# A change to a kernel

A Trainium2 kernel in Tile for eight cores. Each change is traced through the code before it is run; then its result is given, and at the end why.

## The inputs

From the reference program:

~~~python
kernel_name = 'mk_conv_attn_hybrid_d2_conv_nchw384_2a8d00'
~~~

The reference program's inputs, by name, type and shape, before any split over the cores:

~~~text
x: bfloat16 [8, 384, 32, 32]
L0_conv_qkv_w: bfloat16 [384, 1152]
L0_conv_qkv_b: bfloat16 [1152]
L0_conv_proj_w: bfloat16 [384, 384]
L0_conv_proj_b: bfloat16 [384]
L0_conv_mlp_w1: bfloat16 [2, 192]
L0_conv_mlp_b1: bfloat16 [192]
L0_conv_mlp_w2: bfloat16 [192, 8]
L0_conv_mlp_b2: bfloat16 [8]
L1_attn_qkv_w: bfloat16 [1152, 384]
L1_attn_proj_w: bfloat16 [384, 384]
L1_attn_proj_b: bfloat16 [384]
L1_ffn_W1: bfloat16 [1536, 384]
L1_ffn_b1: bfloat16 [1536]
L1_ffn_W2: bfloat16 [384, 1536]
L1_ffn_b2: bfloat16 [384]
~~~

## The kernel

This version passes the check below. Parts that the changes do not touch are left out, as marked.

~~~python
import math
from collections import deque
from contextlib import ExitStack
import numpy as np
import ml_dtypes
import concourse.bass as bass
import concourse.tile as tile
from concourse import mybir
from concourse.libnrt import PhysicalAddress
from concourse.replica_groups import get_dma_mask_from_physical, logical_to_physical_core_id
F32 = mybir.dt.float32
BF = mybir.dt.bfloat16
ALU = mybir.AluOpType
ACTF = mybir.ActivationFunctionType
AX = mybir.AxisListType
L = 128.0 - 1e-5
HOT = {(0, 1, 3), (1, 1, 2)}
BIG = 2.0**100
def input_shard_spec():
    return {"x": (("core_a", "core_b", "hbm"), None, None, None)}
def _consts():
    c = {}
    A = np.zeros((128, 3, 32), np.float32)
    AT = np.zeros((32, 3, 128), np.float32)
# ... lines 25 to 35 left out
    M = np.full((128, 2), BIG, np.float32)
# ... lines 37 to 55 left out
PE, ACT, DVE, POOL, SP = (
# ... lines 57 to 62 left out
OFF = dict(
    E=0, hid=32, xb=48, xg=54, xgr=150.25, grid=60, tabS=68, wqp=76.5, wq0=82.5, hold=32,
# ... lines 65 to 69 left out
LIVE = {"t2", "rt2", "y1", "F2", "ymx", "ymn", "gathA", "gathB", "y2", "res", "t2L"}
SAFE = dict(
# ... lines 72 to 76 left out
class Aside:
    def __init__(self, nc, scratch):
        self.nc, self.scratch = nc, scratch
    def _sbuf(self, x):
        if not isinstance(x, bass.AP) or x.tensor.space != bass.MemoryType.PSUM:
            return x
        t = self._view(x)
        self.nc.scalar.activation(t, x, ACTF.Copy)
        return t
    def _view(self, x):
        t = self.scratch()[0 : x.shape[0], 0 : math.prod(x.shape[1:])]
        return t.rearrange("p (a b) -> p a b", b=x.shape[2]) if len(x.shape) == 3 else t
    def scalar_tensor_tensor(self, out, in0, scalar, in1, op0, op1):
        t = self._view(in0)
        self.tensor_scalar(t, in0, scalar, None, op0=op0)
        self.tensor_tensor(out, t, in1, op=op1)
    def __getattr__(self, op):
        if op in ("bn_stats", "bn_aggr", "tensor_reduce", "reciprocal"):
            return getattr(self.nc.vector, op)
        def run(out, *a, **k):
            if "accum_out" in k:
                return getattr(self.nc.vector, op)(out, *a, **k)
            return getattr(self.nc.gpsimd, op)(out, *(self._sbuf(x) for x in a), **k)
        return run
def kernel(tc: tile.TileContext, ins: dict, outs: list) -> None:
    nc = tc.nc
    out = outs[0]
    V, S, P, T = nc.vector, nc.scalar, nc.gpsimd, nc.tensor
    es = ExitStack()
    AR = es.enter_context(tc.tile_pool(name="arena", bufs=1))
    K = es.enter_context(tc.tile_pool(name="keep", bufs=1))
    W = es.enter_context(tc.tile_pool(name="work", bufs=2))
    PT = es.enter_context(tc.tile_pool(name="pt", bufs=8))
    dram = es.enter_context(tc.tile_pool(name="dram", bufs=1, space=bass.MemoryType.DRAM))
    psS = es.enter_context(tc.tile_pool(name="psS", bufs=2, space=bass.MemoryType.PSUM))
    psA = es.enter_context(tc.tile_pool(name="psA", bufs=2, space=bass.MemoryType.PSUM))
    psM = es.enter_context(tc.tile_pool(name="psM", bufs=2, space=bass.MemoryType.PSUM))
    cache, mode = {}, []
    def big(nm, shape, dt):
        key = nm if nm in LIVE or not mode else "safe_" + nm
        if key not in cache:
            cache[key] = AR.tile(shape, dt, name=key, offset=int((OFF if key == nm else SAFE)[nm] * 1024))
        return cache[key]
    def keep(shape, dt, name):
        if name not in cache:
            cache[name] = K.tile(shape, dt, name=name)
        return cache[name]
    def wf():
        return W.tile([128, 512], F32, name="wf", tag="wf", bufs=4)
    def wb():
        return W.tile([128, 512], BF, name="wb", tag="wb", bufs=8)
    def pm_():
        return psM.tile([128, 512], F32, name="pm")
    cf, cb, cg = _consts()
    def const(nm, arr, dt, eng):
        if dt == BF:
            arr = arr.astype(ml_dtypes.bfloat16)
        h = nc.inline_tensor(np.ascontiguousarray(arr))
        t = big(nm, list(arr.shape), dt) if nm in OFF else keep(list(arr.shape), dt, name="c_" + nm)
        eng.dma_start(out=t[:], in_=h[:, :])
        return t
# ... lines 138 to 142 left out
    def body(safe):
        V = Aside(nc, wf) if safe else nc.vector
# ... lines 145 to 155 left out
        for ct in range(3):
            nc.sync.dma_start(out=wq0[:, ct, :], in_=ins["L0_conv_qkv_w"].rearrange("(t p) o -> p t o", p=128)[:, ct, :])
        cA = const("A", cf["A"], F32, nc.gpsimd)
        cAT = const("AT", cf["AT"], F32, nc.gpsimd)
        w2p = keep([128, 2, 32], BF, name="w2p")
        V.memset(w2p[:], 0.0)
# ... lines 162 to 170 left out
        V.memset(bq[:], 0.0)
        qkb = ins["L0_conv_qkv_b"]
        for h in range(2):
            nc.gpsimd.dma_start(
                out=bq[64 * h : 64 * h + 48, :], in_=qkb[0:768].rearrange("(j h d) -> d h j", h=2, d=48)[:, h, :]
            )
        cB = const("B", cb, BF, nc.sync)
        eye, cen = cB[:, 0:128], cB[:, 128:256]
        i8 = cB[:, 256:288].rearrange("p (t r) -> p t r", r=8)
        t8 = cB[:, 288:800].rearrange("p (t r) -> p t r", r=128)
        G1, G2 = cB[:, 800:860], cB[:, 860:875]
        bv = keep([128, 3], BF, name="bv")
        w1n = big("w1n", [128, 9, 384], BF)
        nc.sync.dma_start(out=w1n[:], in_=ins["L1_attn_qkv_w"].rearrange("(t p) c -> p t c", p=128))
        wp0n = big("wp0n", [128, 3, 384], BF)
        nc.sync.dma_start(out=wp0n[:], in_=ins["L0_conv_proj_w"].rearrange("(t p) c -> p t c", p=128))
        nc.sync.dma_start(out=bv[:], in_=qkb[768:1152].rearrange("(t p) -> p t", p=128))
        bp0 = keep([128, 3], BF, name="bp0")
        nc.sync.dma_start(out=bp0[:], in_=ins["L0_conv_proj_b"].rearrange("(t p) -> p t", p=128))
        mhalf = keep([128, 4], F32, name="mhalf")
        P.memset(mhalf[:], -0.5)
        wqp = big("wqp", [128, 3, 8, 2, 64], BF)
        P.memset(wqp[:], 0.0)
        V1 = big("V1", [128, 8, 6, 65], BF)
        P.memset(V1[:, :, :, 64:65], 1.0)
        def warm(n):
            for _ in range(n):
                ps = pm_()
                T.matmul(ps[:], eye, cB[:, 288:800], start=True, stop=True)
        hid = big("hid", [128, 6 * 1008], BF)
        def hidden(k):
            ps = psS.tile([128, 2, 512], F32, name="ps")
            for q in range(2):
                if k < 4:
                    m0 = (2 * k + q) * 504
                    T.matmul(ps[:, q, 0:504], w1m[:, 0:128], grid[:, m0 : m0 + 504], start=True, stop=True)
                else:
                    for r in range(2):
                        m0 = r * 2016 + (2 * (k - 4) + q) * 504
                        T.matmul(
                            ps[64 * r : 64 * r + 64, q, 0:504], w1m[:, 128:192], grid[:, m0 : m0 + 504], start=True, stop=True
                        )
            S.activation(
                hid[:, k * 1008 : k * 1008 + 1008].rearrange("p (q n) -> p q n", q=2),
                ps[:, :, 0:504],
                ACTF.Gelu,
                scale=1.0 / 31.0,
            )
        w1rs = keep([128, 9], F32, name="w1rs")
        def rowsum(j):
            jk = wb()
            V.tensor_scalar(
                jk[:, 0:384], w1n[:, j, :], -1.0 / 384, None, op0=ALU.mult, op1=ALU.add, accum_out=w1rs[:, j : j + 1]
            )
        st = keep([128, 3, 2, 6], F32, name="st")
        mv = keep([128, 3, 2], F32, name="mv")
        ms = keep([128, 3], F32, name="ms")
        for ct in range(3):
            for hf in range(2):
                V.bn_stats(st[:, ct, hf, :], xb[:, ct, hf * 512 : hf * 512 + 512])
            V.bn_aggr(mv[:, ct, :], st[:, ct, :, :])
        V.tensor_tensor(ms[:], mv[:, :, 0], mv[:, :, 0], op=ALU.mult)
        for k in range(5):
            hidden(k)
        pg = pm_()
        for ct in range(3):
            T.matmul(pg[0:32, 0:2], cA[:, ct * 32 : ct * 32 + 32], mv[:, ct, :], start=ct == 0, stop=False)
        for ct in range(3):
            T.matmul(pg[0:32, 1:2], cA[:, ct * 32 : ct * 32 + 32], ms[:, ct : ct + 1], start=False, stop=ct == 2)
        hidden(5)
        gt = keep([32, 3], F32, name="gt")
        V.tensor_copy(gt[:, 1:2], pg[0:32, 0:1])
        V.scalar_tensor_tensor(gt[:, 2:3], gt[:, 1:2], gt[:, 1:2], pg[0:32, 1:2], op0=ALU.mult, op1=ALU.subtract)
        V.tensor_scalar(gt[:, 2:3], gt[:, 2:3], -1.0, 0.0, op0=ALU.mult, op1=ALU.max)
        V.tensor_scalar(gt[:, 2:3], gt[:, 2:3], 1e-5, None, op0=ALU.add)
        P.tensor_tensor(gt[:, 0:1], gt[:, 2:3], mhalf[0:32, 0:1], op=ALU.pow)
        V.scalar_tensor_tensor(gt[:, 1:2], gt[:, 1:2], -1.0, gt[:, 0:1], op0=ALU.mult, op1=ALU.mult)
        for ct in range(3):
            V.tensor_copy(wqp[:, ct, :, :, 0:48], wq0[:, ct, 0:768].rearrange("p (j h d) -> p j h d", h=2, d=48))
        tabS = big("tabS", [128, 1008], BF)
        ps = psS.tile([128, 2, 512], F32, name="ps")
        for q in range(2):
            for g in range(4):
                m0 = (2 * g + q) * 504
                T.matmul(ps[32 * g : 32 * g + 32, q, 0:504], w2p[:, 0, :], hid[:, m0 : m0 + 504], start=True, stop=False)
            for g in range(4):
                r, c0 = g // 2, 4032 + ((2 * g + q) % 4) * 504
                rr = slice(64 * r, 64 * r + 64)
                T.matmul(ps[32 * g : 32 * g + 32, q, 0:504], w2p[rr, 1, :], hid[rr, c0 : c0 + 504], start=False, stop=True)
            if q == 0:
                pg2 = pm_()
                for ct in range(3):
                    T.matmul(pg2[:, 2 * ct : 2 * ct + 2], cAT[:, ct * 128 : ct * 128 + 128], gt[:, 0:2], start=True, stop=True)
        S.preload_act_table_set("natural_log_exp_and_others")
        S.activation(
            tabS[:].rearrange("p (q n) -> p q n", q=2),
            ps[:, :, 0:504],
            ACTF.Identity if safe else ACTF.Exp,
            bias=b2m[:, 0:1],
        )
        tab = cache.setdefault("tab", None) or dram.tile([8, 4032], BF, name="tab")
        cache["tab"] = tab
        for g in range(4):
            nc.sync.dma_start(out=tab[:, g * 1008 : g * 1008 + 1008], in_=tabS[32 * g : 32 * g + 8, :])
        E = big("E", [128, 8, 2048], BF)
        tap = tab[:]
        for h in range(8):
            for a in range(4):
                nc.sync.dma_start(
                    out=E[32 * a : 32 * a + 32, h, 0:2044],
                    in_=bass.AP(tap.tensor, tap.offset + h * 4032 + 3 - a, [[64, 32], [1, 2044]]),
                )
        E4 = E[:].rearrange("p h (x u) -> p h x u", u=64)
        sc = keep([128, 3, 2], F32, name="sc")
        V.tensor_copy(sc[:], pg2[:, 0:6].rearrange("p (t k) -> p t k", k=2))
        xg = big("xg", [128, 3, 1024], BF)
        xgr = big("xgr", [128, 3, 1024], BF)
        for ct in range(3):
            V.tensor_scalar(xg[:, ct, :], xb[:, ct, :], sc[:, ct, 0:1], sc[:, ct, 1:2], op0=ALU.mult, op1=ALU.add)
        for ct in range(3):
            src = xb[:, ct, :].rearrange("p (y x) -> p y x", x=32)[:, :, ::-1]
            dst = xgr[:, ct, :].rearrange("p (y x) -> p y x", x=32)
            (P if ct == 2 else V).tensor_scalar(dst, src, sc[:, ct, 0:1], sc[:, ct, 1:2], op0=ALU.mult, op1=ALU.add)
        qT = big("qT", [128, 4, 1024], BF)
        kT = big("kT", [128, 4, 1024], BF)
        V0 = big("V0", [128, 8, 8, 49], BF)
        V.memset(V0[:, :, :, 48:49], 1.0)
        def l0_qk(j, hf, eng="v"):
            ps = pm_()
            for ct in range(3):
                T.matmul(
                    ps[:],
                    wqp[:, ct, j, :, :].rearrange("p h d -> p (h d)"),
                    (xg if j < 4 else xgr)[:, ct, hf * 512 : hf * 512 + 512],
                    start=ct == 0,
                    stop=ct == 2,
                )
            if eng == "s":
                if j >= 4:
                    dst, src = kT[:, j - 4, hf * 512 : hf * 512 + 512], ps[:]
                else:
                    dst = qT[:, j, :].rearrange("p (x y) -> p y x", y=32)[:, hf * 16 : hf * 16 + 16, :]
                    src = ps[:].rearrange("p (y x) -> p y x", x=32)
                S.activation(dst, src, ACTF.Identity, bias=bq[:, j : j + 1])
            elif j < 4:
                dst = qT[:, j, :].rearrange("p (x y) -> p y x", y=32)[:, hf * 16 : hf * 16 + 16, :]
                V.tensor_scalar(dst, ps[:].rearrange("p (y x) -> p y x", x=32), bq[:, j : j + 1], None, op0=ALU.add)
            else:
                V.tensor_scalar(kT[:, j - 4, hf * 512 : hf * 512 + 512], ps[:], bq[:, j : j + 1], None, op0=ALU.add)
        def l0_v(kt, eng="v"):
            ps = pm_()
            for ct in range(3):
                T.matmul(
                    ps[:, 0:384], xgr[:, ct, kt * 128 : kt * 128 + 128], wq0[:, ct, 768:1152], start=ct == 0, stop=ct == 2
                )
            src = ps[:, 0:384].rearrange("p (h d) -> p h d", d=48)
            if eng == "v":
                V.tensor_copy(V0[:, kt, :, 0:48], src)
            else:
                S.activation(V0[:, kt, :, 0:48], src, ACTF.Copy)
        l0_qk(0, 0)
        l0_qk(0, 1, "s")
        l0_qk(4, 0)
        cM = const("M", cf["M"], F32, nc.sync)
        vecs = keep([128, 24], BF, name="vecs")
        vecf = keep([128, 24], F32, name="vecf")
        nc.sync.dma_start(out=vecs[:, 0:3], in_=ins["L1_attn_proj_b"].rearrange("(t p) -> p t", p=128))
        nc.sync.dma_start(out=vecs[:, 3:15], in_=ins["L1_ffn_b1"].rearrange("(t p) -> p t", p=128))
        nc.sync.dma_start(out=vecs[:, 15:18], in_=ins["L1_ffn_b2"].rearrange("(t p) -> p t", p=128))
        bp1f, fb1f, fb2f = vecf[:, 0:3], vecf[:, 3:15], vecf[:, 15:18]
        ones = keep([128, 128], BF, name="ones")
        b2r = keep([128, 384], BF, name="b2r")
        P.memset(b2r[:], 0.0)
# ... lines 344 to 355 left out
        def late_x():
            pb = pm_()
            for ct in range(3):
                for k in range(3):
                    T.matmul(
                        pb[:, ct : ct + 1], wp0n[:, k, ct * 128 : ct * 128 + 128], bv[:, k : k + 1], start=k == 0, stop=k == 2
                    )
            V.tensor_tensor(bp0f[:], pb[:, 0:3], bp0[:], op=ALU.add)
        w1T = big("w1T", [128, 3, 1152], BF)
        wp1T = big("wp1T", [128, 3, 384], BF)
        def l1_weights():
            rs = w1rs
            for j0 in range(0, 9, 3):
                def red(j0=j0):
                    for j in range(j0, j0 + 3):
                        P.tensor_scalar(w1n[:, j, :], w1n[:, j, :], 1.0, rs[:, j : j + 1], op0=ALU.mult, op1=ALU.add)
                yield red
            for j0 in range(0, 9, 3):
                for ct in range(3):
                    def tr(j0=j0, ct=ct):
                        ps = pm_()
                        for j in range(j0, j0 + 3):
                            T.matmul(
                                ps[:, (j - j0) * 128 : (j - j0) * 128 + 128],
                                w1n[:, j, ct * 128 : ct * 128 + 128],
                                cen if j < 6 else eye,
                                start=True,
                                stop=True,
                            )
                        V.tensor_copy(w1T[:, ct, j0 * 128 : j0 * 128 + 384], ps[:, 0:384])
                    yield tr
            def turned():
                nc.sync.dma_start_transpose(out=wp1T[:], in_=ins["L1_attn_proj_w"][:, :])
# ... lines 389 to 398 left out
        class Block:
            def __init__(self, l, hf, p):
                self.l, self.hf, self.p = l, hf, p
                self.hs = slice(hf * 512, hf * 512 + 512)
                self.pt = {}
            def scores(self, kt, dst=None):
                k, q, o = (kT, qT, 0) if self.l == 0 else (qk1, qk1, 3)
                ps = psS.tile([128, 2, 512], F32, name="ps")
                for h in range(2):
                    r = slice(64 * h, 64 * h + 64)
                    T.matmul(
                        ps[:, h, :], k[r, o + self.p, kt * 128 : kt * 128 + 128], q[r, self.p, self.hs], start=True, stop=True
                    )
                pt = PT.tile([128, 2, 512], BF, name="pt", tag="pt", bufs=8) if dst is None else dst
                S.activation(pt[:], ps[:], ACTF.Exp, scale=s0 if self.l == 0 else 0.125)
                self.pt[kt] = pt
            def emult(self, kt, eng):
                off = 28 - 4 * kt
                pt = self.pt[kt][:].rearrange("p h (x y) -> p h x y", y=32)
                eng.tensor_tensor(
                    pt,
                    pt,
                    E4[:, 2 * self.p : 2 * self.p + 2, self.hf * 16 : self.hf * 16 + 16, off : off + 32],
                    op=ALU.mult,
                )
            def pv(self, kt, head=None):
                pt = self.pt[kt]
                if kt == 0 and head is None:
                    n = 1 if self.l == 0 else 2
                    self.acc = [psA.tile([128, 512], F32, name="acc") for r in range(n)]
                for h in range(2) if head is None else (head,):
                    for c in range(4):
# ... lines 431 to 437 left out
                        T.matmul(
                            o, pt[:, h, c * 128 : c * 128 + 128], v, start=kt == 0 and first, stop=kt == 7 and last
                        )
            def exact(self):
                k, q, o = (kT, qT, 0) if self.l == 0 else (qk1, qk1, 3)
                n = 1 if self.l == 0 else 2
                self.acc = [psA.tile([128, 512], F32, name="acc") for r in range(n)]
                M, mb, dg = (big(nm, [128, w], F32) for nm, w in (("sM", 512), ("smb", 512), ("sdg", 128)))
                lg = y1[:].rearrange("p o n -> p (o n)").bitcast(F32)
                for h in range(2):
                    r = slice(64 * h, 64 * h + 64)
                    for kt in range(8):
                        ps = psS.tile([128, 2, 512], F32, name="ps")
                        T.matmul(
                            ps[:, 0, :],
                            k[r, o + self.p, kt * 128 : kt * 128 + 128],
                            q[r, self.p, self.hs],
                            start=True,
                            stop=True,
                        )
                        tq = lg[:, kt * 512 : kt * 512 + 512]
# ... lines 459 to 468 left out
                    nc.vector.tensor_reduce(M[:], lg[:, 0:4096].rearrange("p (k q) -> p q k", q=512), axis=AX.X, op=ALU.max)
                    ps = pm_()
                    for c in range(4):
                        T.transpose(ps[:, c * 128 : c * 128 + 128], M[:, c * 128 : c * 128 + 128], eyef[:])
                    mx = W.tile([128, 4], F32, name="mx")
                    nc.vector.tensor_reduce(mx[:], ps[:].rearrange("p (c q) -> p c q", q=128), axis=AX.X, op=ALU.max)
                    ps = pm_()
                    for c in range(4):
                        P.tensor_scalar(dg[:], eyef[:], mx[:, c : c + 1], -1.0, op0=ALU.mult, op1=ALU.mult)
                        T.matmul(ps[:, c * 128 : c * 128 + 128], onesf[:], dg[:], start=True, stop=True)
                    nc.vector.tensor_copy(mb[:], ps[:])
                    for kt in range(8):
                        tq = lg[:, kt * 512 : kt * 512 + 512]
                        P.tensor_tensor(tq, tq, mb[:], op=ALU.add)
                        pt = PT.tile([128, 2, 512], BF, name="pt", tag="pt", bufs=8)
# ... lines 484 to 489 left out
                if self.l == 0:
                    a = self.acc[0][:, 0:392].rearrange("p (h c e) -> p h c e", h=2, e=49)
                    V.reciprocal(rc, a[:, :, :, 48])
                    V.tensor_tensor(
                        OT0[:, self.hf, :, self.p * 96 : self.p * 96 + 96].rearrange("p c (h d) -> p h c d", h=2),
                        a[:, :, :, 0:48],
                        rc.rearrange("p (h c) -> p h c", h=2).unsqueeze(3).to_broadcast([128, 2, 4, 48]),
                        op=ALU.mult,
                    )
                else:
                    for h in range(2):
                        a = self.acc[h][:, 0:260].rearrange("p (c e) -> p c e", e=65)
                        V.reciprocal(rc[:, 4 * h : 4 * h + 4], a[:, :, 64])
                        c0 = (2 * self.p + h) * 64
                        V.tensor_tensor(
                            OT1[:, self.hf, :, c0 : c0 + 64],
                            a[:, :, 0:64],
                            rc[:, 4 * h : 4 * h + 4].unsqueeze(2).to_broadcast([128, 4, 64]),
                            op=ALU.mult,
                        )
        def flip(l, hf, ct, eng="v"):
            OT, O = (OT0, O0) if l == 0 else (OT1, O1)
            ps = pm_()
            for c in range(4):
                T.matmul(
                    ps[:, c * 128 : c * 128 + 128], OT[:, hf, c, ct * 128 : ct * 128 + 128], eye, start=True, stop=True
                )
            if eng == "v":
                V.tensor_copy(O[:, ct, hf * 512 : hf * 512 + 512], ps[:])
            else:
                S.activation(O[:, ct, hf * 512 : hf * 512 + 512], ps[:], ACTF.Copy)
        chain, quick, back, aside = deque(), deque(), [], []
        def drive(steps, pvs, post, rate):
            n, done, i, mul, last = len(steps), 0, 0, 0, 0
            when = {}
            while i < n or done < len(pvs) or chain or quick:
                if i < n:
                    b, kt, dst = steps[i]
                    b.scores(kt, dst)
                    if b.l == 1:
                        when[id(b), kt] = i
                served = 0
                for _ in range(2):
                    if done < len(pvs):
                        b, kt, lag = pvs[done]
                        if (id(b), kt) in when and when[id(b), kt] + lag <= i:
                            b.pv(kt)
                            done += 1
                            served += 1
                            if kt == 7:
                                b.finish()
                                key = (b.l, b.hf, b.p)
                                for q, (gap, f) in enumerate(post.get(key, [])):
                                    if len(post[key]) == 1:
                                        quick.append((i + 2, f))
                                    else:
                                        chain.append((i + (0 if key in HOT else 2) if q == 0 else 0, gap, f))
                                if key == (1, 1, 2):
                                    tail.append(True)
                                    late = [t for t in chain if t[2] in ffn_first]
                                    rest = [(0, t[1], t[2]) for t in chain if t[2] not in ffn_first]
                                    chain.clear()
                                    chain.extend(rest[:7] + [(0, 0, t[2]) for t in late] + rest[7:])
                                if b.l == 1:
                                    break
                busy = served == 2 and i > 64
                while quick and quick[0][0] <= i:
                    quick.popleft()[1]()
                    busy = True
                for _ in range(rate(i)):
                    if chain and chain[0][0] <= i and last + chain[0][1] <= i:
                        chain.popleft()[2]()
                        last = i
                        busy = True
                while aside and aside[0][0] <= i:
                    aside.pop(0)[1]()
                live = [t for t in back if t[0] <= i]
                need = 0
                for j, t in enumerate(live):
                    need = max(need, -(-(j + 1) // max(1, t[1] - i)))
                if i < n and not busy and need == 0:
                    warm(1)
                for t in live[:need]:
                    t[2]()
                    back.remove(t)
                for _ in range(2):
                    if mul < i and mul < n and steps[mul][0].l == 0 and i >= 5:
                        b, kt, _ = steps[mul]
                        b.emult(kt, P if mul % 4 == 1 and (mul < 34 or 48 < mul < 58) else V)
                        when[id(b), kt] = i
                        mul += 1
                i += 1
        def l0_proj(hf, ct):
            hs = slice(hf * 512, hf * 512 + 512)
            ps = pm_()
            for k in range(3):
                T.matmul(ps[:], wp0n[:, k, ct * 128 : ct * 128 + 128], O0[:, k, hs], start=k == 0, stop=k == 2)
            xv = xb[:, ct, :].rearrange("p (y x) -> p x y", x=32)[:, hf * 16 : hf * 16 + 16, :]
            pv = ps[:].rearrange("p (x y) -> p x y", y=32)
            V.scalar_tensor_tensor(
                t1[:, ct, hs].rearrange("p (x y) -> p x y", y=32), pv, bp0f[:, ct : ct + 1], xv, op0=ALU.add, op1=ALU.add
            )
            P.tensor_copy(t1b[:, ct, hs], t1[:, ct, hs])
            if hf == 0 or ct == 2:
                for c in range(3) if hf == 1 else (ct,):
                    P.tensor_tensor(tsq[:, c, hs], t1b[:, c, hs], t1b[:, c, hs], op=ALU.mult)
        def l1_qk(hf, js, fast):
            hs = slice(hf * 512, hf * 512 + 512)
            n = len(js)
            raws, sqs = [], []
            for j in js:
                def mm(j=j):
                    ps = pm_()
                    for ct in range(3):
                        T.matmul(ps[:], w1T[:, ct, j * 128 : j * 128 + 128], t1b[:, ct, hs], start=ct == 0, stop=ct == 2)
                    raw, sq = wb(), wb()
                    V.tensor_copy(raw[:], ps[:])
                    if fast:
                        S.activation(sq[:], ps[:], ACTF.Square)
                    else:
                        V.tensor_tensor(sq[:], raw[:], raw[:], op=ALU.mult)
                    raws.append(raw)
                    sqs.append(sq)
                yield mm
            rt = []
            def nrm():
                r = W.tile([8, 512], BF, name="r8", bufs=2)
                rt.append(r)
                ps = pm_()
                for i in range(n):
                    T.matmul(ps[0 : 2 * n, :], i8[:, i, 0 : 2 * n], sqs[i][:], start=i == 0, stop=i == n - 1)
                ln = W.tile([8, 512], F32, name="ln8", bufs=1)
                S.activation(ln[0 : 2 * n, :], ps[0 : 2 * n, :], ACTF.Ln)
                S.activation(r[0 : 2 * n, :], ln[0 : 2 * n, :], ACTF.Exp, bias=cb63[0 : 2 * n, 0:1], scale=-0.5)
            yield nrm
            for i, j in enumerate(js):
                def ap(i=i, j=j):
                    bc = pm_()
                    T.matmul(bc[:], t8[0 : 2 * n, i, :], rt[0][0 : 2 * n, :], start=True, stop=True)
                    V.tensor_tensor(qk1[:, j, hs], raws[i][:], bc[:], op=ALU.mult)
                yield ap
        def l1_v(hf):
            rt = []
            def stats():
                r1 = W.tile([128, 4], F32, name="r1", bufs=2)
                rt.append(r1)
                ps = pm_()
                for k in range(4):
                    ks = slice((4 * hf + k) * 128, (4 * hf + k) * 128 + 128)
                    for q, src in enumerate((t1b, tsq)):
                        for ct in range(3):
                            T.matmul(
                                ps[:, 2 * k + q : 2 * k + q + 1], src[:, ct, ks], ones[:, 0:1], start=ct == 0, stop=ct == 2
                            )
                mm = W.tile([128, 4, 2], F32, name="mm")
                V.tensor_scalar(mm[:], ps[:, 0:8].rearrange("p (k q) -> p k q", q=2), 1.0 / 384, None, op0=ALU.mult)
                vr = W.tile([128, 4], F32, name="vr")
                V.tensor_tensor(vr[:], mm[:, :, 0], mm[:, :, 0], op=ALU.mult)
                V.tensor_tensor(vr[:], mm[:, :, 1], vr[:], op=ALU.subtract)
                V.tensor_scalar(vr[:], vr[:], 0.0, None, op0=ALU.max)
                S.activation(vr[:], vr[:], ACTF.Ln, bias=epst[:, 0:1])
                S.activation(r1[:], vr[:], ACTF.Exp, scale=-0.5)
            yield stats
            for k in range(4):
                def vk(k=k):
                    kt = 4 * hf + k
                    ps = pm_()
                    for ct in range(3):
                        T.matmul(
# ... lines 659 to 671 left out
                yield vk
        def mk(f, *a):
            return lambda: f(*a)
        t2 = big("t2", [128, 3, 1024], F32)
# ... lines 676 to 678 left out
        def l1_proj(hf, ct):
            hs = slice(hf * 512, hf * 512 + 512)
            ps = pm_()
            for p in range(3):
                T.matmul(ps[:], wp1T[:, p, ct * 128 : ct * 128 + 128], O1[:, p, hs], start=p == 0, stop=p == 2)
            V.scalar_tensor_tensor(t2[:, ct, hs], ps[:], bp1f[:, ct : ct + 1], t1[:, ct, hs], op0=ALU.add, op1=ALU.add)
            if hf == 0:
                P.tensor_copy(t2b[:, ct, hs], t2[:, ct, hs])
                V.tensor_tensor(tsq2[:, ct, hs], t2b[:, ct, hs], t2b[:, ct, hs], op=ALU.mult)
            else:
                S.activation(t2b[:, ct, hs], t2[:, ct, hs], ACTF.Copy)
                S.activation(tsq2[:, ct, hs], t2[:, ct, hs], ACTF.Square)
        def ln2(hf):
# ... lines 692 to 694 left out
            def a():
                mn, rr, vr = wf(), wf(), wf()
                st2.extend((mn, rr, vr))
                pmn = pm_()
                for ct in range(3):
                    T.matmul(pmn[:], ones[:], t2b[:, ct, hs], start=ct == 0, stop=ct == 2)
                if hf == 0:
                    V.tensor_scalar(mn[:], pmn[:], 1.0 / 384, None, op0=ALU.mult)
                else:
                    S.activation(mn[:], pmn[:], ACTF.Copy, scale=1.0 / 384)
                psq = pm_()
                for ct in range(3):
                    T.matmul(psq[:], ones[:], tsq2[:, ct, hs], start=ct == 0, stop=ct == 2)
# ... lines 708 to 713 left out
                for ct in range(3):
                    (P if hf == 0 or ct == 2 else V).tensor_tensor(df[:, ct, :], t2[:, ct, hs], mn[:], op=ALU.subtract)
            def root():
                rr, vr = st2[1:3]
                S.activation(vr[:], vr[:], ACTF.Ln, bias=epst[:, 0:1])
                S.activation(rr[:], vr[:], ACTF.Exp, scale=-0.5)
# ... lines 720 to 722 left out
                def b(ct=ct):
                    V.tensor_tensor(u[:, ct, hs], df[:, ct, :], st2[1][:], op=ALU.mult)
# ... lines 725 to 727 left out
        def ffn_weights():
            f1n = big("f1n", [128, 12, 384], BF)
            nc.sync.dma_start(out=f1n[:], in_=ins["L1_ffn_W1"].rearrange("(t p) c -> p t c", p=128))
            f2n = big("f2n", [128, 3, 1536], BF)
            nc.sync.dma_start(out=f2n[:], in_=ins["L1_ffn_W2"].rearrange("(t p) c -> p t c", p=128))
            for wn, nt, nf, G, dst, gs, no, nm in (
                (f1n, 12, 384, G1, F1, 307, 1536, "1"),
                (f2n, 3, 1536, G2, F2, 76, 384, "2"),
            ):
                gm = keep([128, 5], F32, name="gm" + nm)
                gb = keep([128, 5], F32, name="wm" + nm)
                def mean(wn=wn, gm=gm, nt=nt, nf=nf, G=G):
                    ps = pm_()
                    pieces = [(k, f) for k in range(nt) for f in range(0, nf, 128)]
                    for i, (k, f) in enumerate(pieces):
                        T.matmul(
                            ps[:, 0:5],
                            wn[:, k, f : f + 128],
                            G[:, 5 * k : 5 * k + 5],
                            start=i == 0,
                            stop=i == len(pieces) - 1,
                        )
                    V.tensor_copy(gm[:], ps[:, 0:5])
                def bcast(gm=gm, gb=gb, cnt=gs * nf):
                    ps = pm_()
                    T.matmul(ps[:, 0:5], onesf[:], gm[:], start=True, stop=True)
                    V.tensor_scalar(gb[:], ps[:, 0:5], -BIG / cnt, None, op0=ALU.mult)
                def turned(dst=dst, nm=nm):
                    nc.sync.dma_start_transpose(out=dst[:], in_=ins["L1_ffn_W" + nm][:, :])
                yield turned
                yield mean
                yield bcast
                for g in range(5):
                    def dif(g=g, dst=dst, gb=gb, gs=gs, no=no):
                        w = dst[:, :, g * gs : g * gs + gs]
                        P.tensor_scalar(w, w, BIG, gb[:, g : g + 1], op0=ALU.mult, op1=ALU.add)
                        if g == 0:
                            P.memset(dst[:, :, 5 * gs : no], 0.0)
                    yield dif
                for c0 in range(3):
                    def clip(c0=c0, dst=dst):
                        w = dst[:].rearrange("p c o -> p (c o)")[:, c0 * 1536 : c0 * 1536 + 1536]
                        V.tensor_scalar(w, w, 1.0, -1.0, op0=ALU.min, op1=ALU.max)
                    yield clip
        y1 = big("y1", [128, 12, 1024], BF)
        y1m = keep([128, 26], F32, name="y1m")
        P.memset(y1m[:], 0.0)
        ymx = big("ymx", [128, 512], BF)
        ymn = big("ymn", [128, 512], BF)
        tail, owed = [], []
        def ymset():
            P.memset(ymx[:], 0.0)
            P.memset(ymn[:], 0.0)
        def ffn1(hf, o):
            hs = slice(hf * 512, hf * 512 + 512)
            ps = pm_()
            for ct in range(3):
                T.matmul(ps[:], F1[:, ct, o * 128 : o * 128 + 128], u[:, ct, hs], start=ct == 0, stop=ct == 2)
            if safe:
                S.activation(y1[:, o, hs], ps[:], ACTF.Identity, bias=fb1f[:, o : o + 1])
                return
            if hf == 0 and not tail:
                V.tensor_scalar(
                    y1[:, o, hs],
                    ps[:],
                    fb1f[:, o : o + 1],
                    None,
                    op0=ALU.add,
                    op1=ALU.max,
                    accum_out=y1m[:, 12 * hf + o : 12 * hf + o + 1],
                )
            else:
                S.activation(y1[:, o, hs], ps[:], ACTF.Identity, bias=fb1f[:, o : o + 1])
                owed.append(y1[:, o, hs])
                while owed and hf == 1:
                    y = owed.pop(0)
                    V.tensor_tensor(ymx[:], ymx[:], y, op=ALU.max)
                    V.tensor_tensor(ymn[:], ymn[:], y, op=ALU.min)
                return
            V.tensor_tensor(ymn[:], ymn[:], y1[:, o, hs], op=ALU.min)
        back.append((0, 3, mk(l0_qk, 4, 1, "s")))
        for kt in range(8):
            back.append((0, kt // 2 + 6, mk(l0_v, kt, "v" if kt % 4 == 3 else "s")))
        for p in range(1, 4):
            for j, hf in ((p, 0), (p + 4, 0), (p + 4, 1), (p, 1)):
                by = 8 * p + (4 if (j, hf) == (p + 4, 1) else 0)
                at = 0 if p == 1 else by - {(p, 0): 6, (p + 4, 0): 4, (p, 1): 2, (p + 4, 1): 3}[j, hf]
                back.append((at, by if p == 1 else at + 1, mk(l0_qk, j, hf, "s" if p == 1 else "v")))
        back.append((0, 33, late_x))
        def extreme(c):
            jk = wf()[:].bitcast(BF)
            V.tensor_scalar(
                jk[:, 0:1008], tabS[:], 1.0, None, op0=ALU.mult, op1=(ALU.max, ALU.min)[c], accum_out=tbr[:, c : c + 1]
            )
        for j in range(9):
            rowsum(j)
        for c in range(0 if safe else 2):
            extreme(c)
        for k, f in enumerate(l1_weights()):
            at = (15, 18, 20, 23, 25, 27, 29, 31, 32, 33, 34, 35, 20)[k]
            back.append((at, at + 1, f))
        back.sort(key=lambda t: t[1])
        b0 = {(hf, p): Block(0, hf, p) for hf in range(2) for p in range(4)}
        b1 = {(hf, p): Block(1, hf, p) for hf in range(2) for p in range(3)}
        hold = None if safe else big("hold", [128, 8, 2, 512], BF)
        steps = [(b0[hf, p], kt, None) for hf in range(2) for p in range(4) for kt in range(8)]
        for p in range(3):
            for kt in range(4):
                steps.append((b1[0, p], kt, None if p == 0 or safe else hold[:, 4 * p - 4 + kt, :, :]))
        steps += [(b1[0, p], kt, None) for p in range(3) for kt in range(4, 8)]
        steps += [(b1[1, p], kt, None) for p in range(3) for kt in range(8)]
        pvs = [(b0[hf, p], kt, 1 if (hf, p) == (1, 3) and kt > 3 else 3 if (hf, p) != (0, 0) else 1) for hf in range(2) for p in range(4) for kt in range(8)]
        pvs += [(b1[hf, p], kt, 4 if kt < 2 else 2) for hf in range(2) for p in range(3) for kt in range(8)]
        def fl(l, hf, ct, eng="v"):
            return (1, mk(flip, l, hf, ct, eng))
        pj = {hf: [mk(l0_proj, hf, ct) for ct in range(3)] for hf in range(2)}
        a03, a14, a25 = (list(l1_qk(0, js, False)) for js in ([0, 3], [1, 4], [2, 5]))
        v0, v1 = list(l1_v(0)), list(l1_v(1))
        k1 = list(l1_qk(1, [3, 4, 5], True))
        pr = {hf: [mk(l1_proj, hf, ct) for ct in range(3)] for hf in range(2)}
        ln = {hf: list(ln2(hf)) for hf in range(2)}
        rt2 = big("rt2", [128, 3, 1024], BF)
        def early(ct):
            P.tensor_copy(
                rt2[:, ct, :].rearrange("p (y x) -> p x y", x=32), t2[:, ct, :].rearrange("p (x y) -> p x y", y=32)
            )
        flag = keep([1, 1], mybir.dt.int32, "flag")
        def vet():
            bad = keep([128, 6], F32, "bad")
            flat = rca[:].rearrange("p a b -> p (a b)")
            V.tensor_reduce(bad[:, 0:1], flat, axis=AX.X, op=ALU.max)
            V.tensor_reduce(bad[:, 1:2], flat, axis=AX.X, op=ALU.min)
            V.tensor_scalar(bad[:, 2:3], bad[:, 0:1], 1e20, None, op0=ALU.is_gt)
            V.scalar_tensor_tensor(bad[:, 3:4], bad[:, 1:2], 1e-30, bad[:, 2:3], op0=ALU.is_lt, op1=ALU.add)
            V.scalar_tensor_tensor(bad[:, 4:5], tbr[:, 0:1], 4e8, bad[:, 3:4], op0=ALU.is_gt, op1=ALU.add)
            V.scalar_tensor_tensor(bad[:, 5:6], tbr[:, 1:2], 2.5e-9, bad[:, 4:5], op0=ALU.is_lt, op1=ALU.add)
            ps = pm_()
            T.matmul(ps[0:1, 0:1], onesf[:, 0:1], bad[:, 5:6], start=True, stop=True)
            V.tensor_copy(flag[:], ps[0:1, 0:1])
        def load():
            loaded.append(nc.values_load(flag[0:1, 0:1], min_val=0, max_val=768))
        ffn_first = [mk(ffn1, 0, o) for o in range(12)]
        post = {
            (0, 0, 1): [fl(0, 0, 0)],
            (0, 0, 2): [fl(0, 0, 1)],
            (0, 0, 3): [fl(0, 0, 2), (2, pj[0][0]), (1, pj[0][1]), (1, pj[0][2])]
            + [(3, a03[0]), (1, a03[1]), (1, a14[0]), (1, a03[2]), (1, a14[1]), (1, v0[0]), (1, a03[3]), (1, a03[4])]
            + [(1, a14[2]), (1, a25[0]), (1, a25[1]), (1, v0[1]), (1, a14[3]), (1, a14[4]), (1, a25[2])]
            + [(1, v0[2]), (1, v0[3]), (1, a25[3]), (1, a25[4]), (1, v0[4])],
            (0, 1, 1): [fl(0, 1, 0)],
            (0, 1, 2): [fl(0, 1, 1)],
            (0, 1, 3): [fl(0, 1, 2, "s"), (2, pj[1][0]), (0, pj[1][1]), (1, pj[1][2])]
            + [(1, k1[0]), (1, k1[1]), (0, k1[2]), (1, v1[0]), (1, k1[3]), (1, v1[1]), (0, v1[2])]
            + [(1, k1[4]), (0, k1[5]), (1, k1[6]), (0, v1[3]), (1, v1[4])],
            (1, 0, 0): [fl(1, 0, 0)],
            (1, 0, 1): [fl(1, 0, 1)],
            (1, 0, 2): [fl(1, 0, 2), (2, pr[0][0]), (1, pr[0][1]), (1, pr[0][2]), (2, ln[0][0]), (2, ln[0][1])]
            + [(2, ln[0][2]), (0, ln[0][3]), (0, ln[0][4])]
            + [(2 if o == 0 else 1, f) for o, f in enumerate(ffn_first)],
            (1, 1, 0): [fl(1, 1, 0)],
            (1, 1, 1): [fl(1, 1, 1)],
            (1, 1, 2): [fl(1, 1, 2, "s")] + [(0, f) for f in pr[1]] + [(0, vet)] + [(0, f) for f in ln[1]]
            + [(0, f) for o in range(12) for f in ([load] if o == 8 else []) + [mk(ffn1, 1, o)] + ([mk(early, o // 2 - 1)] if o in (2, 4, 6) else [])],
        }
        def serial():
# ... lines 893 to 899 left out
            for kt in range(8):
                l0_v(kt)
            late_x()
            for f in l1_weights():
# ... lines 904 to 933 left out
            nc.vector.tensor_reduce(
# ... lines 935 to 937 left out
                op=ALU.max,
                apply_absolute_value=True,
            )
            for ct in range(3):
# ... lines 942 to 946 left out
        for k, f in enumerate(q1):
            at = (76, 77, 78, 80, 82, 83, 84)[k]
            back.append((at, at + 1, f))
        back.append((74, 80, ymset))
        fw = list(ffn_weights())
        w1f, w2f = fw[1:11], fw[12:]
        back.append((66, 66, fw[0]))
        back.append((66, 66, fw[11]))
        for w, at, off, on in ((w1f, 79, 82, 89), (w2f, 85, 89, 97)):
            for k in range(2):
                back.append((at + k, at + k + 1, w[k]))
            for k in range(5):
                aside.append((off + k, w[2 + k]))
            for k in range(3):
                aside.append((on + k, w[7 + k]))
        aside.sort(key=lambda t: t[0])
        back.sort(key=lambda t: t[1])
        drive(steps, pvs, post, lambda i: 2 if 60 <= i < 112 else 1 if i < 60 else 40)
        return t2, rt2, y1, y1m, ymx, ymn, F2, b2r, ones, onesf, eyef, warm, flag
# ... lines 966 to 969 left out
    with safe_so_far.Else():
        mode.append(True)
        body(True)
    ov = out.rearrange("b (t p) h w -> t p b (h w)", p=128)
    gathA = big("gathA", [128, 3, 3, 1024], BF)
# ... lines 975 to 1009 left out
    def gamma(mx, n, nm, meanwhile=lambda ct: None):
        g1 = keep([128, 1], F32, name=nm + "1")
        V.tensor_reduce(g1[:], mx[:, 0:n], axis=AX.X, op=ALU.max)
        ps = pm_()
        T.transpose(ps[0:1, 0:128], g1[:], eyef[:])
        meanwhile(0)
# ... lines 1016 to 1021 left out
        V.tensor_scalar(g2[:, 1:2], g2[:, 1:2], L, None, op0=ALU.mult)
        ps = pm_()
        T.matmul(ps[:, 0:3], onesf[0:1, :], g2[:, 0:3], start=True, stop=True)
        meanwhile(2)
        g = keep([128, 3], F32, name=nm)
        V.tensor_copy(g[:], ps[:, 0:3])
        return g
    V.tensor_reduce(y1m[:, 24:25], ymx[:], axis=AX.X, op=ALU.max)
    V.tensor_reduce(y1m[:, 25:26], ymn[:], axis=AX.X, op=ALU.max, apply_absolute_value=True)
    y2p = {}
    for ct in range(2):
        tt = psS.tile([128, 2, 512], F32, name="ps")
        for hf in range(2):
            y2p[ct, hf] = tt[:, hf, :]
    for hf in range(2):
        y2p[2, hf] = psA.tile([128, 512], F32, name="acc")[:]
    def bias2(ct):
        for hf in range(2):
            T.matmul(y2p[ct, hf], b2r[:, ct * 128 : ct * 128 + 128], ones[:, 0:1].to_broadcast([128, 512]), start=True, stop=False)
    g1 = gamma(y1m, 26, "ga", bias2)
    warm(2)
# ... lines 1043 to 1045 left out
    for ct in range(3):
        P.tensor_scalar(t2L[:, ct, :], t2[:, ct, :], 1.0, -L, op0=ALU.mult, op1=ALU.add)
    def ffn2(o, ct, hf):
        T.matmul(
            y2p[ct, hf],
            F2[:, o, ct * 128 : ct * 128 + 128],
            y1[:, o, hf * 512 : hf * 512 + 512],
            start=False,
            stop=o == 11,
        )
    y2m = keep([128, 6], F32, name="y2m")
    def peak(ct, hf):
        V.tensor_reduce(y2m[:, 2 * ct + hf : 2 * ct + hf + 1], y2p[ct, hf], axis=AX.X, op=ALU.max, apply_absolute_value=True)
    for o in range(12):
        V.tensor_scalar(y1[:, o, :], y1[:, o, :], g1[:, 1:2], g1[:, 2:3], op0=ALU.min, op1=ALU.max)
        S.activation(y1[:, o, :], y1[:, o, :], ACTF.Gelu, scale=g1[:, 0:1])
        for ct in range(2):
            for hf in range(2):
                ffn2(o, ct, hf)
    for ct in range(2):
# ... lines 1066 to 1074 left out
    for ct in range(3):
# ... lines 1076 to 1084 left out
        )
    gather(cc, cc.sems[3:6], gathB, res, True, (1, 2, 3, 4))
    coll.__exit__(None, None, None)
    man.__exit__(None, None, None)
    es.close()
~~~

## The check

Each version is built for the chip and then run in the instruction-level simulator with its race detector on. The run must end, and the outputs must be finite and agree with the reference within bounds. A version can fail by a data race, a semaphore race, a deadlock, NaN or inf, wrong values, a read of memory that it has not written, or a refusal by the build. The simulator fills memory that was never written with NaN and refuses most reads of bytes that still belong to an earlier tile. Tile gives a tile its slot at its first write; tiles of one tag take their slots in the order in which the code first writes them, while other ready work may be reordered; a deadlock over slots is found when the kernel is built.

## Change 1, to the kernel above

~~~diff
--- before.py
+++ after.py
@@ -807,7 +807,7 @@
             V.tensor_tensor(ymn[:], ymn[:], y1[:, o, hs], op=ALU.min)
         back.append((0, 3, mk(l0_qk, 4, 1, "s")))
         for kt in range(8):
-            back.append((0, kt // 2 + 6, mk(l0_v, kt, "v" if kt % 4 == 3 else "s")))
+            back.append((0, kt // 2 + (6 if kt < 4 else 7), mk(l0_v, kt, "v" if kt % 4 == 3 else "s")))
         for p in range(1, 4):
             for j, hf in ((p, 0), (p + 4, 0), (p + 4, 1), (p, 1)):
                 by = 8 * p + (4 if (j, hf) == (p + 4, 1) else 0)
~~~

### Trace

1. The single hunk changes the deadlines of the `l0_v` entries in `back`. For kt 0..3 they remain 6,6,7,7. For kt 4..7 they move from 8,8,9,9 to 9,9,10,10. Only the order in which `drive` emits closures changes. The buffers concerned are `V0[:, kt, :, 0:48]` and the `psM` tag `pm`. Shapes, tags and semaphores are untouched.

2. Who writes V0? `V.memset(V0[:, :, :, 48:49], 1.0)` writes column 48 only. Columns 0:48 of slab kt come from `l0_v(kt)`: `V.tensor_copy(V0[:, kt, :, 0:48], src)` for kt 3 and 7, and the `S.activation(...Copy)` form otherwise. The reader is `pv(kt)`, through a `v` operand whose line is left out. Each `pv(kt)` for l == 0 pairs with `pt[kt]`, and V0 has 8 slabs of 49 columns, so the value operand is slab kt.

3. When is each pv of block (0,0) emitted? `when` is set by emult at the end of an iteration, under `mul < i` and `i >= 5`, at most two per trip. i=5 handles kt 0,1; i=6 handles 2,3; i=7 handles 4,5; i=8 handles 6,7. The lag for (0,0) is 1 and up to two pvs are served per trip. Thus pv 0,1 fall at i=6, 2,3 at i=7, 4,5 at i=8, and 6,7 at i=9. The `break` applies only to l == 1. The pv section stands before the `live[:need]` section in the same trip.

4. What does a deadline guarantee? `need = max(ceil((j+1)/max(1, t[1]-i)))`, so an entry with deadline d is certain to be emitted only by the end of trip d-1. Slabs 6 and 7 must be emitted by the end of i=8, which the old deadline 9 guaranteed. Deadline 10 guarantees i=9, after the pv section. Whether load pulls them earlier needs the full run.

5. Entries with start 0, sorted by deadline: qk(4,1) at 3; v0,v1 at 6; v2,v3 at 7; qk(1,0), qk(5,0), qk(1,1) at 8; v4,v5 at 9; v6,v7 at 10; qk(5,1) at 12; `late_x` at 33. The next entry to become live is qk(2,0) at i=10; weight entries start at 15 by the printed tuple, so they do not change need before that.
   - i=0: 10 entries by 9 gives ceil(10/9)=2, so qk(4,1) and v0 are emitted.
   - i=1: 10 entries by 10 gives ceil(10/9)=2, so v1 and v2.
   - i=2: 8/8, need 1, v3.
   - i=3: 7/7, qk(1,0).
   - i=4: 6/6, qk(5,0).
   - i=5: 5/5, qk(1,1).
   - i=6: 4/4, v4.
   - i=7: 3/3, v5.
   - i=8: 2 entries by 10 gives 2/2=1, and qk(5,1) gives 3/4, so need 1, v6.
   - i=9: v7, emitted after the pv section.

6. Do slabs 4 and 5 arrive in time? v4 is emitted at i=6 and v5 at i=7, both before pv 4,5 at i=8. Slab 6 is emitted at i=8, ahead of pv(6) at i=9. These close despite the looser deadlines.

7. Slab 7: at i=9 the pv loop serves kt 6 and then kt 7, since `when` = 8 and 8+1 <= 9. The condition tests only `when`, not V0. `l0_v(7)` is emitted later in that same trip. Dependencies follow code order, so the matmuls of `pv(7)` have no write of `V0[:, 7, :, 0:48]` to wait for; the later copy becomes a write after a read. `finish()` then divides this accumulator.

8. Could another line fill slab 7 first? The `serial` function also calls `l0_v`, but that is the safe path; the printed fast path reaches `drive` with `back`. The memset touches column 48 alone. The arena bytes below V0 are either untouched or belonged to an earlier tile; its offset is left out, and both cases are an invalid read.

9. The q and k operands are still in time: qk(1,0), qk(5,0) and qk(1,1) are emitted by i=5, before block (0,1) starts at i=8. qk(5,1) is the only remaining early one: at i=9, 2 entries over 3 give need 1, taking v7; at i=10 with qk(2,0) due at 11, need is 1, and qk(2,0) has the nearer deadline. qk(5,1) at i=11 meets scores kt=4 of block (0,1) at i=12. No fault there.

10. The forecast is that the first fault is `pv(7)` of block (0,0) reading V0 slab 7 before `l0_v(7)` writes it. It follows from emission order, so it occurs on every schedule. A NaN in the output would only be a consequence of that read.

Verdict before the run: it reads memory that it has not written, or goes out of bounds (chance of passing: 4 in 100).

### Result

The version read memory that it had not written, or went out of bounds.

~~~text
concourse.bass_interp.WorkerFailure: Worker process crashed during simulation: 1 (exit code 1), 2 (exit code 1), 3 (exit code 1), 4 (exit code 1), 5 (exit code 1), 6 (exit code 1), 7 (exit code 1), 8 (exit code 1)
Worker 1 raised RuntimeError: Attempt to read data for sbuf tensor V0_308 (id: 38) accessed memory that's partially uninitialized
(The other workers' errors are in this exception's `raised`, and on stderr.)
~~~

## Trying a fix

Step 7 found it. `V0_308` (id 38) in worker 1's message is `V0`, partially uninitialized because columns 0:48 of slab 7 are unwritten at trip 9. `l0_v(6)` and `l0_v(7)` must both keep deadline 9; restoring 7 alone would sort it ahead of 6 and strand slab 6.

~~~diff
--- before.py
+++ after.py
@@ -808,5 +808,5 @@
         back.append((0, 3, mk(l0_qk, 4, 1, "s")))
         for kt in range(8):
-            back.append((0, kt // 2 + (6 if kt < 4 else 7), mk(l0_v, kt, "v" if kt % 4 == 3 else "s")))
+            back.append((0, kt // 2 + (7 if kt in (4, 5) else 6), mk(l0_v, kt, "v" if kt % 4 == 3 else "s")))
         for p in range(1, 4):
             for j, hf in ((p, 0), (p + 4, 0), (p + 4, 1), (p, 1)):
~~~

Slabs 4 to 7 now share deadline 9. Twelve entries are due by 9, so the trips emit 2, 2, 2, then one each: slabs 4, 5, 6, 7 at trips 5, 6, 7, 8, all before their `pv`. The three projections due at 8 come at trips 2 to 4, ahead of block (0,1), and `l0_qk(5, 1)` at trip 9. No buffer grows, so the remaining risk is a left-out line or a hidden second fault, which looks small. Chance of passing: 95 in 100.

The patched version passed the check.

The run confirms that with all four deadlines at 9 the kernel passes; it was not run on a chip. The patch cures the fault: by recount `l0_v(6)` and `l0_v(7)` leave at trips 7 and 8, ahead of their readers. It gives up deadline 10, while slabs 4 and 5 keep their later place behind the three projections. That restoring kt 7 alone would strand slab 6 rests on a recount, not a run.

## Why change 1 failed

The rule comes from the code of `drive`: `pv` is gated only by `when`, never by V0, so the deadline in `back` was the sole guard. Before the change deadline 9 sent `l0_v(7)` out at trip 8, one trip before its reader. A chip would be harmed too: by the code no write of those columns precedes the matmul, so it would multiply whatever bytes lie there (not run).

The trace in hindsight. The forecast was right. Steps 3, 5 and 7 decided it, and they hold on a recount of the deadlines.

Step 1 is false where it says that only the order of the closures changes: on a recount `late_x` moves from trip 11 to trip 13, where `need` was 0 before, so the filler `warm(1)` of trip 13 is no longer emitted. That has no part in the fault.

Step 2 is loose where it says 8 slabs of 49 columns: by the shape `[128, 8, 8, 49]` each slab holds 8 heads of 49 columns. It also took the `v` operand from left-out lines, and step 8 left open whether the bytes were untouched or an earlier tile's. The message settles the tensor and says uninitialized; it does not name the slab or the reader.

To carry over. When a deadline in a hand-made emission list is moved, run the driver trip by trip and check that each producer is emitted before its consumer, including the order of sections within one trip, where the consumer's gate does not test that producer.
